# A change to a kernel

A Trainium2 kernel in Tile for eight cores. Each change is traced through the code before it is run; then its result is given, and at the end why.

## The inputs

From the reference program:

~~~python
kernel_name = 'mk_conv_preact_d2_conv_nchw128_fa776f'
_drawn_inputs = setup_float32
def setup_float32(seed: int = 0):
    np.random.seed(seed)
    _w = jnp.asarray
    def _rec_inputs():
        import jax
        import jax.numpy as jnp
        _gk = jax.random.key(0)
        x = -0.0003929 + 0.9999 * jax.random.normal(jax.random.fold_in(_gk, 1), (8, 128, 128, 128), jnp.float32)
        return x
    x = _rec_inputs()
    def _L0_conv_setup():
        import jax, jax.numpy as jnp
        import numpy as np
        HEADS = 4
        DIM_HEAD = 32
        DIM = 128
        HIDDEN = HEADS * DIM_HEAD
        key = jax.random.key(0)
        k1, k2, k3, k4 = jax.random.split(key, 4)
        B, C, H, W = (8, DIM, 128, 128)
        x = jax.random.normal(k1, (B, C, H, W), dtype=jnp.float32)
        w_qkv = jax.random.normal(k2, (3 * HIDDEN, DIM), dtype=jnp.float32) * (1.0 / np.sqrt(DIM))
        w_out = jax.random.normal(k3, (DIM, HIDDEN), dtype=jnp.float32) * (1.0 / np.sqrt(HIDDEN))
        b_out = jax.random.normal(k4, (DIM,), dtype=jnp.float32) * 0.01
        return {'x': x, 'w_qkv': w_qkv, 'w_out': w_out, 'b_out': b_out}
    _L0_conv_all = _L0_conv_setup()
    _L0_conv_in = {k: v for k, v in _L0_conv_all.items() if k in ('w_qkv', 'w_out', 'b_out', )}
    del _L0_conv_all
    def _L1_conv_setup():
        import jax, jax.numpy as jnp
        import numpy as np
        K = 3
        OUT = 128
        PAD = K // 2
        key = jax.random.key(0)
        k1, k2 = jax.random.split(key)
        x = jax.random.normal(k1, (32, 128, 56, 56), dtype=jnp.float32)
        weight = jax.random.normal(k2, (K * K * OUT, 128), dtype=jnp.float32) * 0.05
        return {'x': x, 'weight': weight}
    _L1_conv_all = _L1_conv_setup()
    _L1_conv_in = {k: v for k, v in _L1_conv_all.items() if k in ('weight', )}
    del _L1_conv_all
    return {
        "x": x,
        "L0_conv_w_qkv": _L0_conv_in["w_qkv"],
        "L0_conv_w_out": _L0_conv_in["w_out"],
        "L0_conv_b_out": _L0_conv_in["b_out"],
        "L1_conv_weight": _L1_conv_in["weight"],
    }
def setup_float32(seed=0):
    import zlib
    import numpy as np
    out = dict(_drawn_inputs(seed))
    spreads = {}
    factors = {'L0_conv_b_out': 6.295}
    for name, (base, spread) in spreads.items():
        noise = np.random.default_rng([zlib.crc32(name.encode()), seed]).standard_normal(out[name].shape)
        drawn = base * np.exp(spread * noise) if base else spread * noise
        out[name] = jnp.asarray(drawn.astype(out[name].dtype))
    for name, factor in factors.items():
        out[name] = (out[name] * factor).astype(out[name].dtype)
    return out
def setup_inputs():
    return {k: jnp.asarray(v).astype(jnp.bfloat16) for k, v in setup_float32(0).items()}
~~~

## The kernel

This version passes the check below.

~~~python
import numpy as np
import concourse.bass as bass
import concourse.tile as tile
from contextlib import ExitStack
from concourse import mybir
from concourse.libnrt import ArmIdentity
from concourse.kernels.custom_comms.operand import get_peer_info
F32 = mybir.dt.float32
BF = mybir.dt.bfloat16
I32 = mybir.dt.int32
ALU = mybir.AluOpType
ACTF = mybir.ActivationFunctionType
ENG = mybir.EngineType
G = 4
NR = G
R = 128 // G
PX = R * 128
CR = 8
NC = R // CR
CPX = CR * 128
NSLOT = 4
HW = 16384
def input_shard_spec():
    return {}
def _core_of_rank(arm, r):
    want = arm.logical - arm.logical % 8 + r
    base = int(arm) - int(arm) % 8
    for k in range(base, base + 8):
        a = ArmIdentity(k, n=128)
        if a.logical == want:
            return a
    raise AssertionError("no such core")
def kernel(tc, ins, outs):
    nc = tc.nc
    out = outs[0]
    x_in = ins["x"]
    wqkv, wout = ins["L0_conv_w_qkv"], ins["L0_conv_w_out"]
    bout, wconv = ins["L0_conv_b_out"], ins["L1_conv_weight"]
    eye = np.eye(128, dtype=np.float32)
    ga = np.kron(np.eye(32, dtype=np.float32), np.full((4, 4), 0.25, np.float32))
    msk = np.kron(np.eye(4, dtype=np.float32), np.ones((32, 32), np.float32))
    consts = nc.inline_tensor(np.concatenate([eye, ga, msk], 1), name="consts_k")
    import ml_dtypes
    eye_d = nc.inline_tensor(eye.astype(ml_dtypes.bfloat16), name="eye_k")
    edge = np.ones((8, 128, 4), np.float32)
    for r in range(8):
        edge[r, :, 0] = 0.0 if r % G == 0 else 1.0
        edge[r, :, 1] = 0.0 if r % G == G - 1 else 1.0
    edge[:, :, 2:4] = edge[:, :, 0:2] - 1.0
    edges = nc.inline_tensor(edge, name="edges_k")
    pid = nc.partition_id()
    h = pid % G
    grp = pid // G
    es = ExitStack()
    with es:
        cst = es.enter_context(tc.sbuf_pool(name="cst", bufs=1))
        big = es.enter_context(tc.sbuf_pool(name="big", bufs=1))
        sm = es.enter_context(tc.sbuf_pool(name="sm", bufs=2))
        ps = es.enter_context(tc.psum_pool(name="ps", bufs=1))
        xs = []
        def new_x():
            xs.append(big.tile([128, R + 2, 128], BF, name="x", bufs=4))
        for k in range(NR):
            new_x()
        def load_x(k, parts):
            n = R // parts
            for j in range(parts):
                nc.sync.dma_start(out=xs[k][:, 1 + j * n:1 + (j + 1) * n, :],
                                  in_=x_in[bass.ds(grp * NR + k, 1), :, bass.ds(h * R + j * n, n), :].rearrange("b c h w -> c (b h) w"))
        def load_halo(k):
            for (row, dst) in (((h * R + 127) % 128, 0), ((h * R + R) % 128, R + 1)):
                nc.sync.dma_start(out=xs[k][:, dst, :],
                                  in_=x_in[bass.ds(grp * NR + k, 1), :, bass.ds(row, 1), :].rearrange("b c h w -> c (b h w)"))
        warm = cst.tile([128, 512], BF, name="warm")
        nc.vector.memset(warm[:], 0.0)
        wact = cst.tile([128, 1], F32, name="wact")
        eyeb = cst.tile([128, 128], BF, name="eyeb")
        nc.scalar.dma_start(out=eyeb[:], in_=eye_d[:, :])
        nc.scalar.activation(out=wact[:], in_=warm[:, 0:1], func=ACTF.Exp)
        load_x(0, 4)
        wq_l = cst.tile([128, 3, 128], BF, name="wq_l")
        nc.sync.dma_start(out=wq_l[:], in_=wqkv[:, :].rearrange("(t d) c -> d t c", t=3))
        ct = cst.tile([128, 384], F32, name="ct")
        nc.sync.dma_start(out=ct[:], in_=consts[:, :])
        wo_l = cst.tile([128, 128], BF, name="wo_l")
        nc.sync.dma_start(out=wo_l[:], in_=wout[:, :])
        bo = cst.tile([128, 1], BF, name="bo")
        nc.sync.dma_start(out=bo[:], in_=bout[:].rearrange("(c o) -> c o", o=1))
        ed = cst.tile([128, 4], F32, name="ed")
        nc.sync.dma_start(out=ed[:], in_=edges[bass.ds(pid, 1), :, :].rearrange("a p f -> p (a f)"))
        load_halo(0)
        load_x(1, 4)
        wc_l = cst.tile([128, 9, 128], BF, name="wc_l")
        def load_rest():
            nc.vector.memset(wc_l[:, 0, 0:1], 0.0)
            nc.vector.memset(xs[2][:, 1, 0:1], 0.0)
            nc.sync.dma_start(out=wc_l[:], in_=wconv[:, :].rearrange("(t o) i -> o t i", t=9))
            load_x(2, 4)
            load_halo(1)
            load_halo(2)
            load_x(3, 4)
            load_halo(3)
        eyef, gaf, mskf = ct[:, 0:128], ct[:, 128:256], ct[:, 256:384]
        onesf = cst.tile([128, 128], F32, name="onesf")
        nc.vector.memset(onesf[:], 1.0)
        xTs = []
        for i in range(2):
            xt = big.tile([128, R, 130], BF, name=f"xT{i}")
            nc.vector.memset(xt[:, :, 128:130], 1.0)
            xTs.append(xt)
        xTs = [xTs[k % 2] for k in range(NR)]
        wkT = cst.tile([128, 128], BF, name="wkT")
        wvT = cst.tile([128, 128], BF, name="wvT")
        woT = cst.tile([128, 128], BF, name="woT")
        wcT = cst.tile([128, 9, 128], BF, name="wcT")
        bof = cst.tile([128, 1], F32, name="bof")
        cU = cst.tile([128, 3, 384], BF, name="cU")
        eyen = cst.tile([128, 128], BF, name="eyen")
        nc.gpsimd.tensor_scalar(out=eyen[:], in0=eyeb[:], scalar1=-1.0, scalar2=None, op0=ALU.mult)
        ex1 = [big.tile([128, G, 130], F32, name=f"exa{k}") for k in range(2)] * 2
        ex2 = [big.tile([128, G, 130], F32, name=f"exb{k}") for k in range(2)] * 2
        land = [big.tile([128, 7, CPX], BF, name=f"land{s}") for s in range(NSLOT)]
        def weights_early():
            wt_ps = ps.tile([128, 8, 128], BF, name="wt_ps", tag="wk", bufs=3)
            nc.tensor.transpose(wt_ps[:, 0], wq_l[:, 1], eyeb[:])
            nc.vector.tensor_copy(out=wkT[:], in_=wt_ps[:, 0])
        def weights_mid():
            wt_ps = ps.tile([128, 8, 128], BF, name="wt_ps2", tag="wk", bufs=3)
            nc.tensor.transpose(wt_ps[:, 1], wq_l[:, 2], eyeb[:])
            nc.tensor.transpose(wt_ps[:, 2], wo_l[:], eyeb[:])
            nc.vector.tensor_copy(out=wvT[:], in_=wt_ps[:, 1])
            nc.vector.tensor_copy(out=woT[:], in_=wt_ps[:, 2])
            nc.vector.tensor_copy(out=bof[:], in_=bo[:])
        def weights_late(q):
            ctp = ps.tile([128, 8, 128], BF, name="ctp", tag="wk", bufs=3)
            for t in range(3):
                nc.tensor.transpose(ctp[:, t], wc_l[:, q * 3 + t], eyeb[:])
            nc.vector.tensor_copy(out=wcT[:, q * 3:(q + 1) * 3], in_=ctp[:, 0:3])
        def weights_planes():
            g = [wcT[:, q * 3:(q + 1) * 3].rearrange("p t o -> p (t o)") for q in range(3)]
            t02 = cst.tile([128, 384], F32, name="t02")
            nc.gpsimd.tensor_add(out=t02[:], in0=g[0], in1=g[2])
            nc.gpsimd.tensor_add(out=cU[:, 1], in0=t02[:], in1=g[1])
            nc.gpsimd.tensor_sub(out=cU[:, 2], in0=t02[:], in1=g[1])
        st = [dict() for _ in range(NR)]
        NP = R // 2
        def halo(k):
            nc.vector.tensor_scalar(out=xs[k][:, 0, :], in0=xs[k][:, 0, :], scalar1=ed[:, 0:1], scalar2=None, op0=ALU.mult)
            nc.vector.tensor_scalar(out=xs[k][:, R + 1, :], in0=xs[k][:, R + 1, :], scalar1=ed[:, 1:2], scalar2=None, op0=ALU.mult)
        def new_v(k):
            st[k]["v"] = big.tile([128, 4, NP, 128], BF, name="v", bufs=2)
        def plane(k, j, half, eng):
            x, v = xs[k], st[k]["v"]
            i0, n = half * (NP // 2), NP // 2
            def d(q):
                return x[:, 2 * i0 + q:2 * i0 + q + 2 * n - 1:2, :]
            a, b, op = ((0, 2, ALU.subtract), (1, 2, ALU.add), (2, 1, ALU.subtract), (1, 3, ALU.subtract))[j]
            eng.tensor_tensor(out=v[:, j, i0:i0 + n, :], in0=d(a), in1=d(b), op=op)
        def rsqrt16(v, tag):
            y0 = sm.tile([128, 1], F32, name="y0" + tag)
            u = [sm.tile([128, 1], F32, name=f"u{i}" + tag) for i in range(2)]
            w = [sm.tile([128, 1], F32, name=f"w{i}" + tag) for i in range(2)]
            def seed():
                nc.vector.tensor_scalar(out=y0[:].bitcast(I32), in0=v[:].bitcast(I32), scalar1=-0.5, scalar2=float(0x5f3759df),
                                        op0=ALU.mult, op1=ALU.add)
            def step(i):
                y = (y0, w[0])[i]
                nc.vector.scalar_tensor_tensor(out=u[i][:], in0=y[:], scalar=v[:], in1=y[:], op0=ALU.mult, op1=ALU.mult)
                nc.vector.scalar_tensor_tensor(out=w[i][:], in0=u[i][:], scalar=(-3.0, -12.0)[i], in1=y[:],
                                               op0=ALU.add, op1=ALU.mult)
            return [seed, lambda: step(0), lambda: step(1), w[1]]
        def stage1(k, on_act=(1, 3)):
            s = st[k]
            xT = xTs[k]
            ng = R // 8
            tps = {}
            def evac(g, b0, b1, act):
                src, dst = tps[g][:, b0:b1], xT[:, g * 8 + b0:g * 8 + b1, 0:128]
                if act:
                    nc.scalar.copy(out=dst, in_=src)
                else:
                    nc.vector.tensor_copy(out=dst, in_=src)
            def t_(g, half):
                x = xs[k]
                if half == 0:
                    tps[g] = ps.tile([128, 8, 128], BF, name="tp", tag="wk", bufs=3)
                for b in range(half * 4, half * 4 + 4):
                    nc.tensor.transpose(tps[g][:, b], x[:, 1 + g * 8 + b, :], eyeb[:])
                if half == 1:
                    evac(g, 0, 8, g in on_act)
            def m_(g, half):
                if g == 0 and half == 0:
                    s["gram"] = ps.tile([128, 512], F32, name="gram", tag="acc", bufs=1)
                for b in range(half * 4, half * 4 + 4):
                    blk = g * 8 + b
                    nc.tensor.matmul(s["gram"][:, 0:129], lhsT=xT[:, blk, 0:128], rhs=xT[:, blk, 0:129],
                                     start=(blk == 0), stop=(blk == R - 1))
                if g == ng - 1 and half == 1:
                    (nc.scalar.copy if k > 1 else nc.vector.tensor_copy)(out=ex1[k][:, 0, 0:129], in_=s["gram"][:, 0:129])
            order = [(t_, 0), (t_, 1)]
            for g in range(2, ng):
                order += [(t_, g), (m_, g - 2)]
            order += [(m_, ng - 2), (m_, ng - 1)]
            return [(lambda f=f, g=g, hf=hf: f(g, hf)) for f, g in order for hf in (0, 1)]
        def stats(k):
            s = st[k]
            def a_():
                gt = sm.tile([128, 129], F32, name="gt")
                nc.vector.tensor_reduce(out=gt[:], in_=ex1[k][:, :, 0:129].rearrange("p g f -> p f g"),
                                        axis=mybir.AxisListType.X, op=ALU.add)
                mE = sm.tile([128, 2], F32, name="mE")
                nc.vector.tensor_scalar(out=mE[:, 0:1], in0=gt[:, 128:129], scalar1=1.0 / HW, scalar2=None, op0=ALU.mult)
                junk = sm.tile([128, 128], F32, name="junk", tag="junk", bufs=1)
                nc.vector.tensor_tensor_reduce(out=junk[:], in0=gt[:, 0:128], in1=eyef, scale=1.0 / HW, scalar=1e-5,
                                               op0=ALU.mult, op1=ALU.add, accum_out=mE[:, 1:2])
                s.update(gt=gt, mE=mE)
            def b0():
                g1p = ps.tile([128, 512], F32, name="g1p", tag="ms", bufs=1)
                nc.tensor.matmul(g1p[:, 0:2], lhsT=gaf, rhs=s["mE"][:], start=True, stop=True)
                g1 = sm.tile([128, 2], F32, name="g1")
                nc.vector.tensor_copy(out=g1[:], in_=g1p[:, 0:2])
                ve = sm.tile([128, 1], F32, name="ve")
                nc.vector.scalar_tensor_tensor(out=ve[:], in0=g1[:, 0:1], scalar=g1[:, 0:1], in1=g1[:, 1:2],
                                               op0=ALU.mult, op1=ALU.subtract, reverse1=True)
                s.update(g1=g1, newton=rsqrt16(ve, "a"))
            def b3():
                y = s["newton"][-1]
                wkTs = sm.tile([128, 128], BF, name="wkTs")
                nc.vector.tensor_scalar(out=wkTs[:], in0=wkT[:], scalar1=y[:], scalar2=0.0625, op0=ALU.mult, op1=ALU.mult)
                r1 = sm.tile([128, 1], F32, name="r1")
                nc.vector.tensor_scalar(out=r1[:], in0=y[:], scalar1=0.0625, scalar2=None, op0=ALU.mult)
                s.update(r1=r1, wkTs=wkTs)
            def nw(i):
                s["newton"][i]()
            return [a_, b0, lambda: nw(0), lambda: nw(1), lambda: (nw(2), b3())]
        def stats_late(k):
            s = st[k]
            def a_():
                mE, g1, r1 = s["mE"], s["g1"], s["r1"]
                dg = sm.tile([128, 3, 128], F32, name="dg", bufs=1)
                for i, v in enumerate((mE[:, 0:1], g1[:, 0:1], r1[:])):
                    nc.scalar.activation(out=dg[:, i], in_=eyef, func=ACTF.Identity, scale=v)
                s["dg"] = dg
            def b_():
                mE, g1, r1, gt, dg = s["mE"], s["g1"], s["r1"], s["gt"], s["dg"]
                bcp = ps.tile([128, 384], F32, name="bcp", tag="wk", bufs=3)
                nc.tensor.matmul(bcp[:], lhsT=onesf[:], rhs=dg[:].rearrange("p a b -> p (a b)"), start=True, stop=True)
                bc = sm.tile([128, 384], F32, name="bc")
                nc.scalar.copy(out=bc[:], in_=bcp[:])
                g1bc = bc[:, 128:256]
                wqs = sm.tile([128, 128], BF, name="wqs")
                nc.vector.tensor_tensor(out=wqs[:], in0=wq_l[:, 0], in1=bc[:, 256:384], op=ALU.mult)
                covx = sm.tile([128, 130], F32, name="covx")
                junk2 = sm.tile([128, 128], F32, name="junk2", bufs=1)
                nc.vector.tensor_scalar(out=junk2[:], in0=bc[:, 0:128], scalar1=mE[:, 0:1], scalar2=None, op0=ALU.mult)
                nc.vector.scalar_tensor_tensor(out=covx[:, 0:128], in0=gt[:, 0:128], scalar=1.0 / HW, in1=junk2[:],
                                               op0=ALU.mult, op1=ALU.subtract)
                nc.vector.tensor_sub(out=covx[:, 128:129], in0=mE[:, 0:1], in1=g1[:, 0:1])
                nc.vector.tensor_copy(out=covx[:, 129:130], in_=g1[:, 0:1])
                gb = sm.tile([128, 1], F32, name="gb")
                nc.vector.tensor_add(out=gb[:], in0=g1[:, 0:1], in1=bof[:])
                s.update(g1bc=g1bc, wqs=wqs, covx=covx, gb=gb)
            return [a_, b_]
        def stage2(k):
            s = st[k]
            x, xT = xs[k], xTs[k]
            ng = R // 4
            eTs = {}
            def k_(g):
                wkTs = s["wkTs"]
                kp = ps.tile([128, 4, 128], F32, name="kp", tag="wk", bufs=3)
                for b in range(4):
                    nc.tensor.matmul(kp[:, b], lhsT=x[:, 1 + g * 4 + b, :], rhs=wkTs[:], start=True, stop=True)
                eTs[g] = big.tile([128, 4, 128], BF, name="eT", bufs=4)
                nc.scalar.activation(out=eTs[g][:], in_=kp[:], func=ACTF.Exp)
            def a_(g):
                if g == 0:
                    s["pacc"] = ps.tile([128, 512], F32, name="pacc", tag="acc", bufs=1)
                for b in range(4):
                    blk = g * 4 + b
                    nc.tensor.matmul(s["pacc"][:, 0:129], lhsT=eTs[g][:, b], rhs=xT[:, blk, 0:129],
                                     start=(blk == 0), stop=(blk == R - 1))
                if g == ng - 1:
                    (nc.scalar.copy if k > 1 else nc.vector.tensor_copy)(out=ex2[k][:, 0, 0:129], in_=s["pacc"][:, 0:129])
            order = [(k_, 0), (k_, 1), (k_, 2)]
            for g in range(3, ng):
                order += [(k_, g), (a_, g - 3)]
            order += [(a_, ng - 3), (a_, ng - 2), (a_, ng - 1)]
            return [(lambda f=f, g=g: f(g)) for f, g in order]
        def chain(k):
            s = st[k]
            def mt(n, dt=F32):
                return ps.tile([128, n], dt, name="mp", tag="ms", bufs=1)
            def c0():
                P = sm.tile([128, 129], F32, name="P")
                nc.vector.tensor_reduce(out=P[:], in_=ex2[k][:, :, 0:129].rearrange("p g f -> p f g"),
                                        axis=mybir.AxisListType.X, op=ALU.add)
                rS = sm.tile([128, 1], F32, name="rS")
                nc.vector.reciprocal(out=rS[:], in_=P[:, 128:129])
                pn = sm.tile([128, 128], BF, name="pn")
                nc.vector.scalar_tensor_tensor(out=pn[:], in0=P[:, 0:128], scalar=rS[:], in1=s["g1bc"][:],
                                               op0=ALU.mult, op1=ALU.subtract)
                s["pn"] = pn
            def c1():
                pnTp = mt(128, BF)
                nc.tensor.transpose(pnTp[:], s["pn"][:], eyeb[:])
                pnT = sm.tile([128, 128], BF, name="pnT")
                if k:
                    nc.scalar.activation(out=pnT[:], in_=pnTp[:], func=ACTF.Identity, scale=s["r1"][:])
                else:
                    nc.vector.tensor_scalar(out=pnT[:], in0=pnTp[:], scalar1=s["r1"][:], scalar2=None, op0=ALU.mult)
                s["pnT"] = pnT
            def c2():
                cxp = mt(128)
                nc.tensor.matmul(cxp[:], lhsT=s["pnT"][:], rhs=wvT[:], start=True, stop=True)
                cx = sm.tile([128, 128], BF, name="cx")
                nc.vector.tensor_tensor(out=cx[:], in0=cxp[:], in1=mskf, op=ALU.mult)
                s["cx"] = cx
            def c3():
                up = mt(128)
                nc.tensor.matmul(up[:], lhsT=s["cx"][:], rhs=s["wqs"][:], start=True, stop=True)
                u = sm.tile([128, 128], BF, name="u")
                (nc.scalar.copy if k else nc.vector.tensor_copy)(out=u[:], in_=up[:])
                s["u"] = u
            def c4():
                u = s["u"]
                mp = mt(256)
                nc.tensor.matmul(mp[:, 0:128], lhsT=u[:], rhs=woT[:], start=True, stop=True)
                nc.tensor.matmul(mp[:, 128:256], lhsT=woT[:], rhs=u[:], start=True, stop=True)
                aT = sm.tile([128, 128], F32, name="aT")
                nc.vector.tensor_add(out=aT[:], in0=mp[:, 0:128], in1=eyef)
                a = sm.tile([128, 128], F32, name="a")
                nc.vector.tensor_add(out=a[:], in0=mp[:, 128:256], in1=eyef)
                ab = sm.tile([128, 128], BF, name="ab")
                nc.scalar.copy(out=ab[:], in_=a[:])
                s.update(a=a, aT=aT, ab=ab)
            def c5():
                a, aT, covx, gb = s["a"], s["aT"], s["covx"], s["gb"]
                acp = mt(130)
                nc.tensor.matmul(acp[:], lhsT=aT[:], rhs=covx[:], start=True, stop=True)
                s2 = sm.tile([128, 2], F32, name="s2")
                vc = sm.tile([128, 1], F32, name="vc")
                junk3 = sm.tile([128, 128], F32, name="junk3", tag="junk", bufs=1)
                nc.vector.tensor_tensor_reduce(out=junk3[:], in0=acp[:, 0:128], in1=a[:], scale=1.0, scalar=1e-5,
                                               op0=ALU.mult, op1=ALU.add, accum_out=vc[:])
                nc.vector.tensor_add(out=s2[:, 0:1], in0=acp[:, 128:129], in1=gb[:])
                nc.vector.scalar_tensor_tensor(out=s2[:, 1:2], in0=s2[:, 0:1], scalar=s2[:, 0:1], in1=vc[:],
                                               op0=ALU.mult, op1=ALU.add)
                bp = sm.tile([128, 1], F32, name="bp")
                nc.vector.tensor_sub(out=bp[:], in0=gb[:], in1=acp[:, 129:130])
                s.update(s2=s2, bp=bp)
            def c6():
                bp = s["bp"]
                g2p = mt(2)
                nc.tensor.matmul(g2p[:], lhsT=gaf, rhs=s["s2"][:], start=True, stop=True)
                g2 = sm.tile([128, 2], F32, name="g2")
                nc.vector.tensor_copy(out=g2[:], in_=g2p[:, 0:2])
                ve = sm.tile([128, 1], F32, name="ve2")
                nc.vector.scalar_tensor_tensor(out=ve[:], in0=g2[:, 0:1], scalar=g2[:, 0:1], in1=g2[:, 1:2],
                                               op0=ALU.mult, op1=ALU.subtract, reverse1=True)
                d2 = sm.tile([128, 1], F32, name="d2")
                nc.vector.tensor_sub(out=d2[:], in0=bp[:], in1=g2[:, 0:1])
                *nwt, y = rsqrt16(ve, "b")
                run(nwt)
                ar = sm.tile([128, 128], BF, name="ar")
                nc.vector.tensor_scalar(out=ar[:], in0=s["a"][:], scalar1=y[:], scalar2=0.0625, op0=ALU.mult, op1=ALU.mult)
                beta = sm.tile([128, 1], BF, name="beta")
                nc.vector.tensor_scalar(out=beta[:], in0=d2[:], scalar1=y[:], scalar2=0.0625, op0=ALU.mult, op1=ALU.mult)
                s.update(ar=ar, beta=beta)
                s["wp"] = sm.tile([128, 4, 384], BF, name="wp")
            def c7(q):
                ar, wp = s["ar"], s["wp"]
                wpp = ps.tile([128, 384], F32, name="wpp", tag="wk", bufs=3)
                if q in (0, 3):
                    nc.tensor.matmul(wpp[:], lhsT=ar[:], rhs=wcT[:, 2 * q:2 * q + 3].rearrange("p t o -> p (t o)"), start=True, stop=True)
                else:
                    for t in (1, 0, 2):
                        nc.tensor.matmul(wpp[:, t * 128:(t + 1) * 128], lhsT=ar[:], rhs=cU[:, q, t * 128:(t + 1) * 128],
                                         start=True, stop=(t != 1))
                        if t == 1:
                            nc.tensor.matmul(wpp[:, 128:256], lhsT=s["ab"][:], rhs=(eyeb, eyen)[q - 1][:], start=False, stop=True)
                hf = 0.5 if q in (1, 2) else 1.0
                if k or q in (1, 2):
                    nc.scalar.mul(out=wp[:, q], in_=wpp[:], mul=hf)
                else:
                    nc.vector.tensor_scalar(out=wp[:, q], in0=wpp[:], scalar1=hf, scalar2=None, op0=ALU.mult)
            def c8():
                bp, beta = s["bp"], s["beta"]
                b9p = mt(9)
                for t in range(9):
                    nc.tensor.matmul(b9p[:, t:t + 1], lhsT=wcT[:, t], rhs=beta[:], start=True, stop=True)
                bt = sm.tile([128, 3, 3], F32, name="bt")
                nc.vector.tensor_copy(out=bt[:], in_=b9p[:].rearrange("p (a b) -> p a b", a=3))
                hx = sm.tile([128, 3, 3], F32, name="hx")
                nc.vector.tensor_reduce(out=hx[:, :, 1], in_=bt[:], axis=mybir.AxisListType.X, op=ALU.add)
                nc.vector.tensor_sub(out=hx[:, :, 0], in0=hx[:, :, 1], in1=bt[:, :, 0])
                nc.vector.tensor_sub(out=hx[:, :, 2], in0=hx[:, :, 1], in1=bt[:, :, 2])
                bd = sm.tile([128, 3], F32, name="bd")
                nc.vector.scalar_tensor_tensor(out=bd[:], in0=hx[:, 0], scalar=bp[:], in1=hx[:, 1], op0=ALU.add, op1=ALU.add)
                nc.vector.tensor_add(out=bd[:], in0=bd[:], in1=hx[:, 2])
                s.update(bd=bd, hx=hx)
            def c9():
                hx = s["hx"]
                df = sm.tile([128, 2, 3], F32, name="df")
                (nc.vector if k else nc.gpsimd).tensor_scalar(out=df[:, 0], in0=hx[:, 0], scalar1=ed[:, 2:3], scalar2=None, op0=ALU.mult)
                (nc.vector if k else nc.gpsimd).tensor_scalar(out=df[:, 1], in0=hx[:, 2], scalar1=ed[:, 3:4], scalar2=None, op0=ALU.mult)
                rb = sm.tile([128, 2, 128], BF, name="rb")
                (nc.scalar.copy if k else nc.gpsimd.tensor_copy)(out=rb[:, :, 1:127], in_=df[:, :, 1:2].to_broadcast([128, 2, 126]))
                (nc.scalar.copy if k else nc.gpsimd.tensor_copy)(out=rb[:, :, 0:1], in_=df[:, :, 0:1])
                (nc.scalar.copy if k else nc.gpsimd.tensor_copy)(out=rb[:, :, 127:128], in_=df[:, :, 2:3])
                s.update(rb=rb)
            return [c0, c1, c2, c3, c4, c5, c6, lambda: c7(1), c8, lambda: c7(2), lambda: c7(3), lambda: c7(0), c9]
        ys = {}
        def conv(k, c, part=None):
            n = 4 if part is None else 2
            p0 = 2 * part if part else 0
            s = st[k]
            def u_(j, i):
                v, wp, bd, rb = s["v"], s["wp"], s["bd"], s.get("rb")
                if i == 0:
                    if j == 1 and not part:
                        ys[k, c] = big.tile([128, CPX], BF, name="y", bufs=4)
                    s["cp"] = ps.tile([128, 4, 128], F32, name="cp", tag="cv", bufs=3)[:, 0:n]
                cp = s["cp"]
                dx = (0, -1, 1)[i]
                ca, cb = max(0, -dx), min(128, 128 - dx)
                nc.tensor.matmul(cp[:, :, ca:cb], lhsT=wp[:, j, (dx + 1) * 128:(dx + 2) * 128],
                                 rhs=v[:, j, c * 4 + p0:c * 4 + p0 + n, ca + dx:cb + dx], start=(i == 0), stop=(i == 2))
                if i != 2:
                    return
                y4 = ys[k, c][:].rearrange("p (h r w) -> p h r w", r=2, w=128)[:, p0:p0 + n]
                if j == 1:
                    s1 = big.tile([128, 4, 128], BF, name="s1", bufs=2)[:, 0:n]
                    nc.scalar.activation(out=s1[:, :, 1:127], in_=cp[:, :, 1:127], func=ACTF.Identity, bias=bd[:, 1:2])
                    nc.scalar.activation(out=s1[:, :, 0:1], in_=cp[:, :, 0:1], func=ACTF.Identity, bias=bd[:, 0:1])
                    nc.scalar.activation(out=s1[:, :, 127:128], in_=cp[:, :, 127:128], func=ACTF.Identity, bias=bd[:, 2:3])
                    s["s1"] = s1
                elif j == 2:
                    s1 = s["s1"]
                    s2 = big.tile([128, 4, 128], BF, name="s2", bufs=2)[:, 0:n]
                    nc.scalar.copy(out=s2[:], in_=cp[:])
                    p = big.tile([128, 4, 128], BF, name="p", bufs=2)[:, 0:n]
                    nc.vector.tensor_add(out=p[:], in0=s1[:], in1=s2[:])
                    q = big.tile([128, 4, 128], BF, name="q", bufs=2)[:, 0:n]
                    nc.vector.tensor_sub(out=q[:], in0=s1[:], in1=s2[:])
                    s.update(p=p, q=q)
                elif j == 0:
                    p = s["p"]
                    if c == 0 and not part:
                        nc.vector.tensor_add(out=p[:, 0], in0=p[:, 0], in1=rb[:, 0])
                    nc.vector.tensor_add(out=y4[:, :, 0, :], in0=cp[:], in1=s["p"][:])
                else:
                    q = s["q"]
                    if c == NC - 1:
                        nc.vector.tensor_add(out=q[:, 3], in0=q[:, 3], in1=rb[:, 1])
                    nc.vector.tensor_sub(out=y4[:, :, 1, :], in0=s["q"][:], in1=cp[:])
            return [(lambda j=j, i=i: u_(j, i)) for j in (1, 2, 3, 0) for i in range(3)]
        def run(units):
            for u in units:
                u()
        def weave(prim, at):
            for i, u in enumerate(prim):
                run(at.get(i, ()))
                u()
            for i in sorted(at):
                if i >= len(prim):
                    run(at[i])
        def spread(sec, first, step):
            return {first + step * i: [u] for i, u in enumerate(sec)}
        def send_ex(cc, ex, k, sem):
            for arm in tc.SwitchCoreId([ENG.Pool], n=128):
                rank = arm.logical % 8
                for j in range(1, G):
                    peer = get_peer_info(arm.pa, _core_of_rank(arm, rank ^ j).pa)
                    cc.remote_dma(ex[k][:, j, 0:129], ex[k][:, 0, 0:129], remote_sem=cc.sems[sem],
                                  pid=peer.peer_pid, routing_id=peer.peer_routing_id, dma_engine_mask=peer.peer_dma_mask)
            n = 16 * (min(G, 4) - 1) + (32 if G == 8 else 0)
            cc.wait_inc(cc.sems[sem], n, acquire=[ex[k][:, 1:G, :]])
        def step_no(k, c):
            return k * NC + c
        def out_rows(img, hh, c):
            r0 = hh * R + c * CR
            return out[img, :, r0:r0 + CR, :].rearrange("c h w -> c (h w)")
        relay = {0: (1,), 1: (2, 3, 4), 4: (5, 6, 7)}
        def credit(cc, s):
            slot = s % NSLOT
            for arm in tc.SwitchCoreId([ENG.Pool], n=128):
                rank = arm.logical % 8
                if rank in relay and rank != 0:
                    cc.wait_inc(cc.sems[CRED + slot], 8 if rank == 4 else 16, block_collective=True)
                for r in relay.get(rank, ()):
                    peer = get_peer_info(arm.pa, _core_of_rank(arm, r).pa)
                    cc.remote_sem_update(cc.sems[CRED + slot], pid=peer.peer_pid, routing_id=peer.peer_routing_id,
                                         dma_engine_mask=peer.peer_dma_mask,
                                         release=[land[slot][:, :, :]] if rank == 0 else [])
        def send_y(cc, k, c, part=None):
            s = step_no(k, c)
            slot = s % NSLOT
            lo, hi = (0, CPX) if part is None else (part * CPX // 2, (part + 1) * CPX // 2)
            y = ys[k, c][:, lo:hi]
            def sem(b):
                return cc.sems[HALF + b] if part else cc.sems[(OUT, OUT2)[b] + slot]
            for arm in tc.SwitchCoreId([ENG.Pool, ENG.SP], n=128):
                rank = arm.logical % 8
                if rank != 0:
                    if s >= NSLOT and rank not in relay:
                        cc.wait_inc(cc.sems[CRED + slot], 16, block_collective=True)
                    peer = get_peer_info(arm.pa, _core_of_rank(arm, 0).pa)
                    cc.remote_dma(land[slot][:, rank - 1, lo:hi], y, remote_sem=sem(0 if rank < 4 else 1),
                                  pid=peer.peer_pid, routing_id=peer.peer_routing_id, dma_engine_mask=peer.peer_dma_mask)
                else:
                    nc.sync.dma_start(out=out_rows(k, 0, c)[:, lo:hi], in_=y)
                    for (b, n, r0, r1) in ((0, 48, 1, 4), (1, 32, 4, 8)):
                        cc.wait_inc(sem(b), n, acquire=[land[slot][:, r0 - 1:r1 - 1, lo:hi]])
                        for r in range(r0, r1):
                            nc.sync.dma_start(out=out_rows((r // G) * NR + k, r % G, c)[:, lo:hi], in_=land[slot][:, r - 1, lo:hi])
            if NSLOT <= s + 2 < NR * NC and part != 0:
                credit(cc, s + 2)
        E1, E2 = 0, NR
        OUT = 2 * NR
        OUT2 = OUT + NSLOT
        CRED = OUT2 + NSLOT
        HALF = CRED + NSLOT
        class Item:
            def __init__(self, fn, pe=0.0, post=(), need=(), lag=0.0, after=()):
                self.fn, self.pe, self.post, self.need, self.lag, self.after = fn, pe, post, need, lag, after
                self.then = ()
                self.free = 0.0
                self.done = False
                self.fin = 0.0
                self.tag = None
                self.closer = self
        HOP = 0.25
        def schedule(cc):
            t = {"pe": 0.0, "dve": 0.0, "act": 0.0, "pool": 0.0}
            first = Item(None)
            first.done = True
            banks = {"cv": [], "wk": [], "ms": []}
            cap = {"cv": 3, "wk": 3, "ms": 1}
            def blocker(it):
                b = banks[it.tag] if it.tag else []
                return [b[-cap[it.tag]].closer] if it.tag and len(b) >= cap[it.tag] else []
            def ready(it):
                return max([n.fin for n in it.need] + [b.free for b in blocker(it)], default=0.0) + it.lag
            def able(it):
                return all(b.done for b in blocker(it)) and all(n.done for n in it.need) and all(n.done for n in it.then) and all(n.done for n in it.after)
            def head_engine(it):
                return "pe" if it.pe else (it.post[0][0] if it.post else None)
            def issue(it):
                now = ready(it)
                if it.tag:
                    banks[it.tag].append(it)
                if it.pe:
                    t["pe"] = now = max(t["pe"], now) + it.pe
                    now = max([now + HOP] + [n.fin for n in it.then])
                for e, d in it.post:
                    t[e] = now = max(t[e], now) + d
                    now += HOP
                    if not it.free or e == "dve" and it.tag != "wk" and it.post[0][0] != "act":
                        it.free = now
                it.fin = now if (it.pe or it.post) else max(now, t["pe"])
                it.fn()
                it.done = True
            def seq(fns, costs, need=(), lag=0.0, after=()):
                out_ = []
                for i, (f, (pe, post)) in enumerate(zip(fns, costs)):
                    out_.append(Item(f, pe, post, need=list(need) if i == 0 else [out_[-1]],
                                     lag=lag if i == 0 else 0.0, after=list(after) if i == 0 else []))
                return out_
            D = lambda d: [("dve", d)]
            A = lambda d: [("act", d)]
            G_ = lambda d: [("pool", d)]
            W = {}
            stat, late, chn, S, E1i, E2i, sendE1, sendE2, V, C = ({} for _ in range(10))
            wv = nc.vector
            def mk_stats(k, need, after):
                stat[k] = seq(stats(k), [(0, D(1.0)), (0.05, D(0.35)), (0, D(0.07)), (0, D(0.55)), (0, D(0.8))], need, 2.6, after)
                stat[k][1].tag = "ms"
                mk_late(k, [stat[k][-1]], [])
            def mk_late(k, need, after):
                late[k] = seq(stats_late(k), [(0, A(0.9)), (0.8, A(0.45) + D(0.8))], need, 0.0, after)
                late[k][1].tag = "wk"
            def mk_chain(k, need, after):
                B = A if k else D
                chn[k] = seq(chain(k), [(0, D(1.2)), (0.07, B(0.2)), (0.07, D(0.2)), (0.07, B(0.2)), (0.13, D(0.4)),
                                        (0.3, D(0.75)), (0.05, D(2.2)), (0.25, A(0.42)), (0.3, D(0.8)), (0.25, A(0.42)), (0.2, B(0.42)),
                                        (0.2, B(0.42)), (0, D(0.3) + A(0.35) if k else G_(1.5))], need, 2.6 if k else 1.8, after)
                for x in (8, 9, 10, 11):
                    chn[k][x].need = [chn[k][6]]
                chn[k][12].need = [chn[k][8]]
                for x in (1, 2, 3, 4, 5, 6, 8):
                    chn[k][x].tag = "ms"
                for x in (7, 9, 10, 11):
                    chn[k][x].tag = "wk"
            def mk_s1(k, need, after):
                units = stage1(k, on_act=(0, 1, 2, 3))
                post = {1: A(0.9), 3: A(0.9), 5: A(0.9), 9: A(0.9), 15: A(0.2) if k > 1 else D(0.2)}
                its = [Item(u, 0.25, post.get(i, []), need=list(need) if i == 0 else []) for i, u in enumerate(units)]
                ev = {0: its[1], 1: its[3], 2: its[5], 3: its[9]}
                for i, g in ((6, 0), (10, 1), (12, 2), (14, 3)):
                    its[i].need = [ev[g]]
                its[15].after = list(after)
                for i in (0, 2, 4, 8):
                    its[i].tag = "wk"
                    its[i].closer = its[i + 1]
                return its
            def mk_s2(k, need, after):
                units = stage2(k)
                its = [Item(u, 0.26) for u in units]
                ki = [0, 1, 2] + [3 + 2 * i for i in range(5)]
                ai = [4 + 2 * i for i in range(5)] + [13, 14, 15]
                for n, i in enumerate(ki):
                    its[i].post = A(0.48)
                    its[i].need = list(need) if n < 3 else []
                    its[i].tag = "wk"
                for n, i in enumerate(ai):
                    its[i].need = [its[ki[n]]]
                its[15].post = A(0.2) if k > 1 else D(0.2)
                its[15].after = list(after)
                return its
            def mk_v(k, after):
                fns = [lambda: (halo(k) if k else None, new_v(k) if k else None)]
                cst_ = [(0, D(0.33))]
                if k == 0:
                    fns = [lambda: plane(0, 2, 0, wv), lambda: plane(0, 0, 0, wv), lambda: plane(0, 3, 0, wv)]
                    cst_ = [(0, D(0.6))] * 3
                    dv = ((1, 1), (2, 1))
                    W[k] = [Item(lambda j=j: plane(0, j, 1, nc.gpsimd), 0, G_(2.1), after=[chn[0][12]]) for j in (0, 3)]
                else:
                    dv = ((1, 0), (2, 0), (1, 1), (2, 1))
                for j, hf in dv:
                    fns.append(lambda j=j, hf=hf: plane(k, j, hf, wv))
                    cst_.append((0, D(0.6)))
                V[k] = seq(fns, cst_, after=after)
                if k:
                    W[k] = [Item(lambda j=j, hf=hf: plane(k, j, hf, nc.gpsimd), 0, G_(2.1), after=[V[k][0]]) for hf in (0, 1) for j in (0, 3)]
            def mk_conv(k):
                for c in range(NC):
                    its = []
                    for part in ((0, 1) if (k, c) == (0, 0) else (None,)):
                        f = 1.0 if part is None else 0.5
                        post = {2: A(0.46 + 0.4 * f), 5: A(0.2 + 0.28 * f) + D(0.2 + 0.47 * f), 8: D(0.06 + 0.54 * f), 11: D(0.06 + 0.54 * f)}
                        for i, u in enumerate(conv(k, c, part)):
                            it = Item(u, 0.262 * f, post.get(i, []))
                            if i % 3 == 0:
                                it.need = [chn[k][(7, 9, 10, 11)[i // 3]]]
                                it.tag = "cv"
                                it.closer = None
                            if i == 2:
                                it.then = [chn[k][8]]
                            if i == 11 and c == 0 and not part:
                                it.then = [chn[k][12]]
                            if i == 8 and c == NC - 1:
                                it.then = [chn[k][12]]
                            its.append(it)
                            if i % 3 == 2:
                                its[-3].closer = it
                        its.append(Item(lambda k=k, c=c, part=part: send_y(cc, k, c, part), need=[its[-1]]))
                    C[k, c] = its
            sent2 = {0: first}
            mk_chain(0, [first], [])
            mk_late(1, [], [chn[0][6]])
            mk_v(0, [])
            sS = mk_s1(2, [], [chn[0][0]])
            sE1 = {2: Item(lambda: send_ex(cc, ex1, 2, E1 + 2), 0, G_(0.4), need=[sS[-1]])}
            s2_1 = mk_s2(1, [], [chn[0][0]])
            sE2 = {1: Item(lambda: send_ex(cc, ex2, 1, E2 + 1), 0, G_(0.4), need=[s2_1[-1]])}
            mk_stats(2, [sE1[2]], [chn[0][-1]])
            mk_chain(1, [sE2[1]], [late[1][-1]])
            s2_2 = mk_s2(2, [stat[2][-1]], [chn[0][0]])
            sE2[2] = Item(lambda: send_ex(cc, ex2, 2, E2 + 2), 0, G_(0.4), need=[s2_2[-1]])
            s1_3 = mk_s1(3, [], [chn[1][0]])
            sE1[3] = Item(lambda: send_ex(cc, ex1, 3, E1 + 3), 0, G_(0.4), need=[s1_3[-1]])
            mk_conv(0)
            mk_conv(1)
            end = {k: C[k, NC - 1][-1] for k in (0, 1)}
            s1_3[0].after = [C[0, 0][-1]]
            mk_stats(3, [sE1[3]], [chn[1][-1]])
            s2_3 = mk_s2(3, [stat[3][-1]], [chn[1][0]])
            sE2[3] = Item(lambda: send_ex(cc, ex2, 3, E2 + 3), 0, G_(0.4), need=[s2_3[-1]])
            mk_chain(2, [sE2[2]], [late[2][-1]])
            chn[2][6].after = [end[0]]
            mk_conv(2)
            mk_chain(3, [sE2[3]], [late[3][-1]])
            chn[3][6].after = [end[1]]
            mk_conv(3)
            mk_v(1, [C[0, 0][-1]])
            mk_v(2, [end[0]])
            mk_v(3, [end[1]])
            for k in range(NR):
                for c in range(NC):
                    for i in C[k, c]:
                        i.after = [V[k][-1], W[k][-1]] if c >= 2 else [V[k][2], W[k][1]] if k else [V[k][2]]
            S = sS + [sE1[2]] + s2_1 + [sE2[1]] + s1_3 + [sE1[3]] + s2_2 + [sE2[2]] + s2_3 + [sE2[3]]
            hot = [chn[0], late[1], chn[1], stat[2], late[2], stat[3], chn[2], late[3], chn[3]]
            cold = [V[k] for k in range(NR)] + [W[k] for k in range(NR)]
            conv_q = [(k * NC + c, i, it) for k in range(NR) for c in range(NC) for i, it in enumerate(C[k, c])]
            t0 = None
            AHEAD = 2
            HG = (1, 0)
            TOL, DUE = 0.15, [-3.0, 1.9, 10.5, 11.9, 24.1, 30.3, 35.2, 35.3, 61.0, 61.9, 62.2, 72.6, 84.0, 94.5, 97.1, 97.1, 103.6]
            while conv_q or S or any(hot) or any(cold):
                cand = []
                for q in hot:
                    if q and able(q[0]) and (q is chn[0] or not conv_q or conv_q[0][:2] >= HG):
                        it = q[0]
                        e = head_engine(it)
                        r = ready(it) - max(t["pe"], t[e])
                        if e != "pe" and t[e] > t["pe"] + 1.5:
                            r = max(r, t[e] - t["pe"] - 1.0)
                        cand.append((max(r, 0.0), 0, q))
                if conv_q:
                    s_, i_, it = conv_q[0]
                    due = 0.0 if t0 is None else t0 + DUE[s_] + (DUE[s_ + 1] - DUE[s_]) * i_ / len(C[s_ // NC, s_ % NC])
                    if able(it) and (t["pe"] >= due - 6.0 or sE2[3].done):
                        late_ = t["pe"] >= due
                        cand.append((max(ready(it) - t["pe"], 0.0), (-0.5 if (s_, i_) < HG else 1) if late_ else 3, conv_q))
                if S and able(S[0]):
                    cand.append((0.0 if S[0].pe == 0 else max(ready(S[0]) - t["pe"], 0.0), 2 if S[0].pe else -1, S))
                for q in cold:
                    if q and able(q[0]):
                        e = q[0].post[0][0]
                        kk = cold.index(q) % NR
                        soon = conv_q and conv_q[0][0] >= kk * NC - AHEAD
                        if t[e] <= t["pe"] + (1.2 if soon else 0.3):
                            cand.append((0.0, 0.5, q))
                        else:
                            cand.append((t[e] - t["pe"], 4, q))
                if not cand:
                    t["pe"] += 0.5
                    continue
                good = [c for c in cand if c[0] <= TOL]
                if good:
                    q = min(good, key=lambda c: c[1])[2]
                else:
                    q = min(cand, key=lambda c: (c[0], c[1]))[2]
                it = q.pop(0)
                if q is conv_q:
                    it = it[2]
                    if t0 is None:
                        t0 = max(t["pe"], ready(it))
                issue(it)
        allbuf = [e[:, :, :] for e in ex1[:2] + ex2[:2] + land]
        with tc.collective(replica_groups=[list(range(8))], shared_outs=allbuf, sems=HALF + 2) as cc:
            with tc.manual_schedule(engines={ENG.PE, ENG.Activation, ENG.DVE, ENG.Pool}):
                def keep_warm(n):
                    wm = ps.tile([128, 512], F32, name="wm", tag="cv", bufs=3)
                    for i in range(n):
                        nc.tensor.matmul(wm[:], lhsT=warm[:, 0:128], rhs=warm[:], start=True, stop=True)
                keep_warm(9)
                s1 = stage1(0) + stage1(1, on_act=(1, 2, 3))
                s1[14:20] = s1[16:20] + s1[14:16]
                s_ = stats(0)
                weave(s1, {20: [lambda: send_ex(cc, ex1, 0, E1)], 22: [weights_early], 24: s_[0:1] + [load_rest, lambda: halo(0)], 27: [lambda: keep_warm(2)], 28: s_[1:]})
                keep_warm(4)
                send_ex(cc, ex1, 1, E1 + 1)
                la, lb = stats_late(0)
                s_ = stats(1)
                V, GP = nc.vector, nc.gpsimd
                new_v(0)
                weave(stage2(0), {1: [la], 3: [weights_mid], 5: [lb],
                                  7: [lambda: weights_late(1)], 8: [s_[0]],
                                  9: [lambda: weights_late(0)], 10: [s_[1]],
                                  11: [lambda: weights_late(2)], 12: s_[2:4], 13: [lambda: plane(0, 1, 0, V)], 14: s_[4:]})
                send_ex(cc, ex2, 0, E2)
                weights_planes()
                schedule(cc)
~~~

## The check

Each version is built for the chip and then run in the instruction-level simulator with its race detector on. The run must end, and the outputs must be finite and agree with the reference within bounds. A version can fail by a data race, a semaphore race, a deadlock, NaN or inf, wrong values, a read of memory that it has not written, or a refusal by the build. The simulator fills memory that was never written with NaN and refuses most reads of bytes that still belong to an earlier tile. Tile gives a tile its slot at its first write; tiles of one tag take their slots in the order in which the code first writes them, while other ready work may be reordered; a deadlock over slots is found when the kernel is built.

## Change 1, to the kernel above

~~~diff
--- before.py
+++ after.py
@@ -239,14 +239,17 @@
                 mE, g1, r1 = s["mE"], s["g1"], s["r1"]
                 dg = sm.tile([128, 3, 128], F32, name="dg", bufs=1)
                 for i, v in enumerate((mE[:, 0:1], g1[:, 0:1], r1[:])):
-                    nc.scalar.activation(out=dg[:, i], in_=eyef, func=ACTF.Identity, scale=v)
+                    if k:
+                        nc.scalar.activation(out=dg[:, i], in_=eyef, func=ACTF.Identity, scale=v)
+                    else:
+                        nc.vector.tensor_scalar(out=dg[:, i], in0=eyef, scalar1=v, scalar2=None, op0=ALU.mult)
                 s["dg"] = dg
             def b_():
                 mE, g1, r1, gt, dg = s["mE"], s["g1"], s["r1"], s["gt"], s["dg"]
                 bcp = ps.tile([128, 384], F32, name="bcp", tag="wk", bufs=3)
                 nc.tensor.matmul(bcp[:], lhsT=onesf[:], rhs=dg[:].rearrange("p a b -> p (a b)"), start=True, stop=True)
                 bc = sm.tile([128, 384], F32, name="bc")
-                nc.scalar.copy(out=bc[:], in_=bcp[:])
+                (nc.scalar.copy if k else nc.vector.tensor_copy)(out=bc[:], in_=bcp[:])
                 g1bc = bc[:, 128:256]
                 wqs = sm.tile([128, 128], BF, name="wqs")
                 nc.vector.tensor_tensor(out=wqs[:], in0=wq_l[:, 0], in1=bc[:, 256:384], op=ALU.mult)
@@ -531,6 +534,7 @@
                 self.tag = None
                 self.closer = self
         HOP = 0.25
+        WCT, X2T = 0.5, 0.5
         def schedule(cc):
             t = {"pe": 0.0, "dve": 0.0, "act": 0.0, "pool": 0.0}
             first = Item(None)
@@ -659,11 +663,23 @@
                     C[k, c] = its
             sent2 = {0: first}
             mk_chain(0, [first], [])
-            mk_late(1, [], [chn[0][6]])
+            mk_stats(1, [first], [])
+            for it in stat[1]:
+                it.lag = 0.0
+            late[1][0].after = [chn[0][6]]
+            wl = [Item(lambda q=q: weights_late(q), 0.2, D(0.27)) for q in (1, 0, 2)]
+            for it in wl:
+                it.tag = "wk"
+            wl[0].lag = WCT
+            wl.append(Item(weights_planes, 0, G_(2.7), need=[wl[2]]))
+            for x in (7, 9, 10, 11):
+                chn[0][x].need = chn[0][x].need + [wl[3] if x in (7, 9) else wl[2]]
+            wq = [wl]
             mk_v(0, [])
             sS = mk_s1(2, [], [chn[0][0]])
+            sS[0].lag = X2T
             sE1 = {2: Item(lambda: send_ex(cc, ex1, 2, E1 + 2), 0, G_(0.4), need=[sS[-1]])}
-            s2_1 = mk_s2(1, [], [chn[0][0]])
+            s2_1 = mk_s2(1, [stat[1][-1]], [chn[0][0]])
             sE2 = {1: Item(lambda: send_ex(cc, ex2, 1, E2 + 1), 0, G_(0.4), need=[s2_1[-1]])}
             mk_stats(2, [sE1[2]], [chn[0][-1]])
             mk_chain(1, [sE2[1]], [late[1][-1]])
@@ -692,7 +708,7 @@
                     for i in C[k, c]:
                         i.after = [V[k][-1], W[k][-1]] if c >= 2 else [V[k][2], W[k][1]] if k else [V[k][2]]
             S = sS + [sE1[2]] + s2_1 + [sE2[1]] + s1_3 + [sE1[3]] + s2_2 + [sE2[2]] + s2_3 + [sE2[3]]
-            hot = [chn[0], late[1], chn[1], stat[2], late[2], stat[3], chn[2], late[3], chn[3]]
+            hot = [chn[0], wl, stat[1], late[1], chn[1], stat[2], late[2], stat[3], chn[2], late[3], chn[3]]
             cold = [V[k] for k in range(NR)] + [W[k] for k in range(NR)]
             conv_q = [(k * NC + c, i, it) for k in range(NR) for c in range(NC) for i, it in enumerate(C[k, c])]
             t0 = None
@@ -702,7 +718,7 @@
             while conv_q or S or any(hot) or any(cold):
                 cand = []
                 for q in hot:
-                    if q and able(q[0]) and (q is chn[0] or not conv_q or conv_q[0][:2] >= HG):
+                    if q and able(q[0]) and (q is chn[0] or q is wl or q is stat[1] or not conv_q or conv_q[0][:2] >= HG):
                         it = q[0]
                         e = head_engine(it)
                         r = ready(it) - max(t["pe"], t[e])
@@ -749,19 +765,12 @@
                         nc.tensor.matmul(wm[:], lhsT=warm[:, 0:128], rhs=warm[:], start=True, stop=True)
                 keep_warm(9)
                 s1 = stage1(0) + stage1(1, on_act=(1, 2, 3))
-                s1[14:20] = s1[16:20] + s1[14:16]
                 s_ = stats(0)
-                weave(s1, {20: [lambda: send_ex(cc, ex1, 0, E1)], 22: [weights_early], 24: s_[0:1] + [load_rest, lambda: halo(0)], 27: [lambda: keep_warm(2)], 28: s_[1:]})
-                keep_warm(4)
+                weave(s1, {16: [lambda: send_ex(cc, ex1, 0, E1)], 18: [weights_early], 20: s_[0:1] + [load_rest, lambda: halo(0)], 28: s_[1:]})
                 send_ex(cc, ex1, 1, E1 + 1)
                 la, lb = stats_late(0)
-                s_ = stats(1)
                 V, GP = nc.vector, nc.gpsimd
                 new_v(0)
-                weave(stage2(0), {1: [la], 3: [weights_mid], 5: [lb],
-                                  7: [lambda: weights_late(1)], 8: [s_[0]],
-                                  9: [lambda: weights_late(0)], 10: [s_[1]],
-                                  11: [lambda: weights_late(2)], 12: s_[2:4], 13: [lambda: plane(0, 1, 0, V)], 14: s_[4:]})
+                weave(stage2(0), {2: [la], 6: [lb], 9: [weights_mid], 11: [lambda: plane(0, 1, 0, V)]})
                 send_ex(cc, ex2, 0, E2)
-                weights_planes()
                 schedule(cc)
~~~

### Trace

1. The diff, hunk by hunk.
   - `stats_late` `a_`: for k == 0 the three `dg` columns move from ScalarE to VectorE `tensor_scalar`.
   - `b_`: for k == 0 the copy `bcp` → `bc` moves to VectorE.
   - `WCT, X2T = 0.5, 0.5`: planner lags.
   - `schedule`: `mk_stats(1, ...)` replaces `mk_late(1, ...)`. A list `wl` holds `weights_late` for q = 1, 0, 2 and then `weights_planes`. `chn[0]` items 7, 9, 10, 11 gain needs on `wl`, `sS[0]` gains a lag, and `s2_1` now needs `stat[1][-1]`.
   - `hot` gains `wl` and `stat[1]`, and its gate exempts both.
   - Prologue: the swap of `s1` indices 14–20 goes, `keep_warm(2)` and `keep_warm(4)` go, and the weave points move. The stage2(0) weave becomes `{2: [la], 6: [lb], 9: [weights_mid], 11: [plane]}`. `stats(1)`, `weights_late` and `weights_planes` leave the prologue.

2. `dg` on VectorE: `in0=eyef` is fp32 SBUF [128,128], `scalar1=v` is an fp32 [128,1] SBUF operand, and the output is fp32 SBUF. The Trainium skill states that VectorE takes a [P,1] operand read per partition. `bc` copies fp32 PSUM to fp32 SBUF, one PSUM input. Both are legal.

3. Does the first weave still send finished Gram data? With R = 32, `ng` = 4, so `order` has 2 + 4 + 2 = 8 entries, times two halves = 16 units. Unit 15 is `m_(3, 1)`, which writes `ex1[0][:, 0, 0:129]`. `send_ex(cc, ex1, 0, E1)` now runs before unit 16, so after that write. Image 1's first `m_` is unit 22, when it opens the next `gram` in tag "acc" (one slot). Unit 15's evacuation, the last read of the first `gram`, is already traced. The old swap had unit 15's work at index 19 with the send at 20. This point closes.

4. First-weave reads: `weights_early` at 18 writes `wkT`. `s_[0]` at 20 reads `ex1[0]`, which the send acquires at 16. `s_[1:]` at 28 produces `g1`, the Newton terms, `wkTs` and `r1`. stage2(0) begins after the weave and reads `s["wkTs"]`, present by then. `load_rest` at 20 still comes before any `weights_late`.

5. Now the second weave, by hand. `weave` runs `at[i]` before `prim[i]`. Trips 0 and 1 run `k_(0)` and `k_(1)`. Before trip 2, `la` runs: it reads `mE`, `g1`, `r1` and writes `dg`. Before trip 6, `lb` runs. Before trip 9, `weights_mid` runs. Before trip 11, the plane runs. Trip 15 ends it.
   What does `lb` read? `onesf` (memset earlier), `dg` (trip 2), `wq_l` (DMA), `gt`, `mE`, `g1` (stats(0)), and lastly `nc.vector.tensor_add(out=gb[:], in0=g1[:, 0:1], in1=bof[:])`.

6. Who writes `bof`? The allocation `bof = cst.tile([128, 1], F32, name="bof")` writes nothing. The DMA `nc.sync.dma_start(out=bo[:], ...)` fills `bo`, the BF16 tile, a different name. The only write of `bof` is `nc.vector.tensor_copy(out=bof[:], in_=bo[:])`, the last line of `weights_mid`. Before the change `weights_mid` stood at 3 and `lb` at 5, so the write came first. After it, `lb` stands at 6 and `weights_mid` at 9: the read is traced three trips before the only write.

7. Could anything reverse that order? Dependencies follow the order in which the code traces accesses, so the later copy becomes a write after a read and waits for the add. Both instructions are VectorE work, and DVE is one of the engines inside `tc.manual_schedule`; the Trainium skill describes VectorE's queue as strict FIFO. No printed line writes `bof` earlier, and image 1's `stats_late` comes only in `schedule`. So the add for image 0 reads four bytes per partition that nothing has written, on every core and every schedule. A tile also gets its slot at its first write, and this read comes before any. If the read were carried out, NaN would enter `gb`, then `s2` and `bp` in `c5`; but the unwritten read is met before any output.

8. The remaining `weights_mid` products: `wvT` is first read in `c2` and `woT` in `c4`, both of `chain(0)`, run by `schedule(cc)` after the weave. Those two are in order.

9. `wcT` and `cU`: `c7(1)` is `chn[0][7]`, needing `wl[3]` (`weights_planes`), which needs `wl[2]`. `able` demands `n.done` for every need, so all three `weights_late` calls and the planes are traced first. `c8` is `chn[0][8]`, whose need is only `chn[0][6]`, yet it reads all nine `wcT[:, t]`. Is it exposed? The list is popped from the front, so item 8 follows item 7, which has already waited for `wl[3]`. That closes it.

10. Does the planner stall? `wl` needs nothing but a "wk" slot; its closers are themselves, done on issue. `stat[1]` needs `first`; its item 1 takes "ms" when the preceding holder is done. `s2_1[0]` needs `stat[1][-1]`, and the gate exempts `stat[1]`, so `s2_1` is not held behind conv. `late[1]` waits for `chn[0][6]` and for `conv_q[0][:2] >= (1, 0)`; image 0's conv items do not need `late[1]`. No cycle shows.

11. `stats(1)` reads `ex1[1][:, :, 0:129]`, acquired by `send_ex(cc, ex1, 1, E1 + 1)` before the second weave. Its `wkTs` is written before `s2_1`'s `k_` looks up `s["wkTs"]`, by the new need. The sm tiles have two slots, and image 0's values occupy the other. The removed `keep_warm` calls only wrote `wm`, which nothing reads.

12. Weighing: the scheduler moves, the `wcT` ordering and the first weave hold on the printed lines. The `bof` read in `lb` ahead of `weights_mid` is certain and depends on no timing. The forecast is a failure on the read of never-written memory. A build refusal of a slotless read, or NaN reported first, are less likely labels for the same fault.

Verdict before the run: it reads memory that it has not written, or goes out of bounds (chance of passing: 3 in 100).

### Result

The version read memory that it had not written, or went out of bounds.

~~~text
concourse.bass_interp.WorkerFailure: Worker process crashed during simulation: 1 (exit code 1), 2 (exit code 1), 3 (exit code 1), 4 (exit code 1), 5 (exit code 1), 6 (exit code 1), 7 (exit code 1), 8 (exit code 1)
Worker 1 raised RuntimeError: Attempt to read data for sbuf tensor bof_154 (id: 26) accessed memory that's uninitialized
(The other workers' errors are in this exception's `raised`, and on stderr.)
~~~

## Trying a fix

Step 6 found this fault: `bof_154` in Worker 1's message is the tile `bof`, read by `lb`'s add into `gb` at weave point 6, while its only write sits in `weights_mid` at point 9. The write has to be traced before `lb`; `weights_early` supplies that without moving either weave point.

~~~diff
--- before.py
+++ after.py
@@ -125,4 +125,5 @@
             nc.tensor.transpose(wt_ps[:, 0], wq_l[:, 1], eyeb[:])
             nc.vector.tensor_copy(out=wkT[:], in_=wt_ps[:, 0])
+            nc.vector.tensor_copy(out=bof[:], in_=bo[:])
         def weights_mid():
             wt_ps = ps.tile([128, 8, 128], BF, name="wt_ps2", tag="wk", bufs=3)
@@ -131,5 +132,4 @@
             nc.vector.tensor_copy(out=wvT[:], in_=wt_ps[:, 1])
             nc.vector.tensor_copy(out=woT[:], in_=wt_ps[:, 2])
-            nc.vector.tensor_copy(out=bof[:], in_=bo[:])
         def weights_late(q):
             ctp = ps.tile([128, 8, 128], BF, name="ctp", tag="wk", bufs=3)
~~~

`weights_early` runs at point 18 of the first weave, so `bof` is written before both readers, `lb` and image 1's late statistics. `bo` is loaded by an earlier DMA that waits on no later work, and no tile or slot is added. `wvT` and `woT` still precede `chain(0)`. The remaining risk is a fault the first one hid, chiefly in the replanned order of exchanges on `ex1` and `ex2`; the slot counts and needs recounted so far show none. Chance of passing: 80 in 100.

The patched version passed the check.

The pass confirms that moving this copy ahead of `lb` suffices; the patched version was not run on a chip. It cures the fault and keeps both weave points. It gives up only the copy's late place: VectorE now waits for `bo` in `weights_early`. Calling `weights_mid` before `lb` would also do. The forecast's "both readers" is false: `stats_late` reads `bof` for all four images. No hidden fault showed.

## Why change 1 failed

The rule comes from the check: memory must be written before it is read. The order in which the code traces accesses fixes the dependences, so a read traced first cannot wait for a later write. Before the change, weave points 3 for `weights_mid` and 5 for `lb` kept the right order.

The fault is not only the simulator's. On hardware the add would take leftover SBUF bytes as the output bias, and `gb` feeds `s2` and `bp`, hence image 0's output.

The trace in hindsight. Steps 5 to 7 decided it, and they hold.

Step 11's "The sm tiles have two slots" is too wide: `junk`, which `stats` also writes, has `bufs=1`, but it is scratch that nothing reads.

The doubts closed in steps 8 to 11 (`wvT`, `woT`, `wcT`, `cU`, the planner, `stats(1)`) are settled for the check by the patched version, which differs in the place of one copy alone. Step 10's "`wl` needs nothing but a "wk" slot" is false of `wl[3]`: that item needs `wl[2]`, as step 9 has it, and takes no slot. No cycle follows from it, since `wl` is popped in order.

To carry over. When a change moves closures between weave points, list for each moved closure every tile it reads and find the traced write of each, down to small ones such as a [128, 1] bias cast; a helper that prepares several tiles must stay ahead of the earliest reader of any of them, or have the early tile's write taken out of it, as here.
